# A change to a kernel

A Trainium2 kernel in raw Bass. Each change is traced through the code before it is run; then its result is given, and at the end why.

## The inputs

From the reference program:

~~~python
kernel_name = 'mk_conv_attn_hybrid_d2_conv_nchw512_r4_bd6749'
~~~

The reference program's inputs, by name, type and shape:

~~~text
x: float32 [8, 128, 56, 56]
L0_conv_qkv_w: float32 [384, 128]
L0_conv_rpb: float32 [16, 13, 13]
L0_conv_proj_w: float32 [128, 128]
L0_conv_proj_b: float32 [128]
L1_attn_Wq: float32 [128, 128]
L1_attn_bq: float32 [128]
L1_attn_Wk: float32 [128, 128]
L1_attn_bk: float32 [128]
L1_attn_Wv: float32 [128, 128]
L1_attn_bv: float32 [128]
L1_attn_Wo: float32 [128, 128]
L1_attn_bo: float32 [128]
L1_ffn_qidx: int32 [128, 128]
L1_ffn_scales: float32 [1024]
L1_ffn_W: float32 [128, 128]
~~~

## The kernel

This version passes the check below. Parts that the changes do not touch are left out, as marked.

~~~python
from contextlib import ExitStack
import numpy as np
import concourse.bass as bass
from concourse import mybir
F32 = mybir.dt.float32
BF16 = mybir.dt.bfloat16
I32 = mybir.dt.int32
ALU = mybir.AluOpType
ACT = mybir.ActivationFunctionType
AX = mybir.AxisListType
P = 128
SIDE = 56
TOK = SIDE * SIDE
BLK = 448
NBLK = TOK // BLK
KSZ = 7
NHEADS = 16
NDIM = P // NHEADS
QI, QJ = 2, 4
WI, WJ = QI + KSZ - 1, QJ + KSZ - 1
KEYS = WI * WJ
UNITS = SIDE // QJ
STRIPS = SIDE // QI
PADJ = KSZ // 2
WIDE = SIDE + 2 * PADJ
VROW = SIDE * 2
MASKED = -1.0e30
ROW_TYPES = [0, 1, 2, STRIPS - 2, STRIPS - 1]
S_BANK = [5, 5, 4]
KPAD = 96
PRIMED = 8
TURN_BANKS = [3, 4, 5, 7]
AHEADS = 8
ADIM = P // AHEADS
GH = 4
GROUPS = AHEADS // GH
CHUNKS = -(-TOK // P)
LAST = TOK - (CHUNKS - 1) * P
Q_PARTS = [0, 1, 2, 0, 1, 0]
K_PARTS = [0, 0, 0, 1, 1, 2]
ROWS = len(Q_PARTS) * ADIM
ROWSM = ROWS + 3
AUNITS = GROUPS * NBLK
ST_BANKS = 3
QCH = 4
QN = BLK // QCH
MAXES = QCH * GH * NBLK
SPREAD_AT, INVERT_AT, PROJECT_AT, UPDATE_AT, TAIL_DONE = 1, 2, 4, 5, 6
MAX_CHUNKS = 22
def max_steps(c):
    at = (c - MAX_CHUNKS) % CHUNKS
    return range(-(-MAXES * at // CHUNKS), -(-MAXES * (at + 1) // CHUNKS))
FIRST_STEPS = max_steps(0).start
def max_banks(beside):
    last, steps = {}, []
    for m in range(MAXES):
        if not beside:
            bank = m % 6
        elif m < max_steps(TAIL_DONE).start:
            bank = [3, 4, 5][m % 3]
        else:
            bank = [7, 3, 4, 5][(m - max_steps(TAIL_DONE).start) % 4]
        steps.append((bank, last.get(bank)))
        last[bank] = m
    return steps, last
def max_step(m):
    return m // (GH * NBLK), m // NBLK % GH, m % NBLK
OWN = 4
NF4 = [-1.0, -0.6961928009986877, -0.5250730514526367, -0.39491748809814453, -0.28444138169288635,
       -0.18477343022823334, -0.09105003625154495, 0.0, 0.07958029955625534, 0.16093020141124725,
       0.24611230194568634, 0.33791524171829224, 0.44070982933044434, 0.5626170039176941,
       0.7229568362236023, 1.0]
NF4_BLOCK = 16
def shape_constants():
    c = np.zeros((P, 4 * P + GH + 3), np.float32)
    p = np.arange(P)
    c[:, 0:P] = np.eye(P)
    c[:, P:2 * P] = 1.0 / P
    c[:, 2 * P:3 * P] = (p[:, None] // 4 == p[None, :] // 4) / 4.0
    c[:, 3 * P:4 * P] = p[:, None] == 32 * (p[None, :] // 32) + ADIM
    c[:, 4 * P:4 * P + GH] = (p[:, None] % 32) // NDIM == np.arange(GH)[None, :]
    c[:, 4 * P + GH] = 1e-5
    c[:, 4 * P + GH + 1] = 1.0
    return c
def window_row(strip):
    return min(max(QI * strip - KSZ // 2, 0), SIDE - WI)
def first_key(i):
    return min(max(i - KSZ // 2, 0), SIDE - KSZ)
def hybrid_block(nc, images, x, consts, qkv_wT, rpb, proj_wT, proj_b, Wq, bq, Wk, bk, Wv, bv, Wo, bo,
                 qidx, scales, WT, out):
    vT_dram = nc.dram_tensor("vT_padded", (SIDE * WIDE, P), F32, kind="Internal").ap()
    with ExitStack() as ctx:
        def sb(name, shape, dt=F32):
            return ctx.enter_context(nc.sbuf_tensor(name, shape, dt))
        def sem(name):
            return ctx.enter_context(nc.semaphore(name))
        X = sb("X", [P, TOK])
        C = sb("C", [P, consts.shape[1]])
        ident, mean_w = C[:, 0:P], C[:, P:2 * P]
        group_w, pick_sum = C[:, 2 * P:3 * P], C[:, 3 * P:4 * P]
        head_mask = C[:, 4 * P:4 * P + GH]
        eps5 = C[:, 4 * P + GH:4 * P + GH + 1]
        W_qkv = sb("W_qkv", [P, 3 * P])
        W_proj = sb("W_proj", [P, P])
        W_q, W_k, W_v = sb("W_q", [P, P]), sb("W_k", [P, P]), sb("W_v", [P, P])
        W_o = sb("W_o", [P, GROUPS, P])
        W_ffn = sb("W_ffn", [P, P])
        bias_cols = sb("bias_cols", [P, 4])
        bv_rows = sb("bv_rows", [P, P])
        nat_bias = sb("nat_bias", [P, len(ROW_TYPES), 3, KEYS])
        KP = sb("KP", [P, GROUPS, GH, TOK], BF16)
        stats = sb("stats", [P, NBLK, 6])
# ... lines 113 to 119 left out
        scale_blocks = sb("scale_blocks", [P, P // NF4_BLOCK])
        arena = sb("arena", [P, 32192])
        def part(at, n, dt=F32):
            v = arena[:, at:at + n]
            return v if dt == F32 else v.bitcast(dt)
        QP = part(0, GROUPS * GH * TOK // 2, BF16).rearrange("p (g t) -> p g t", g=GROUPS)
        q_parts = part(12800, 4704, BF16).rearrange("p (n t) -> p n t", n=3)
        k_parts = part(17504, 4704, BF16).rearrange("p (n t) -> p n t", n=3)
        VA = part(22208, 6400).rearrange("p (c h e) -> p c h e", c=CHUNKS, h=AHEADS)
        PB = [part(at, GH * BLK).rearrange("p (h t) -> p h t", h=GH) for at in (28608, 30400, 15936)]
        XN = part(28608, TOK)
        XF = part(12800, TOK)
        SD, SQ = part(0, TOK), part(3200, TOK)
        q_full, q_rest = part(22208, TOK), part(25344, TOK)
        k_full, k_rest = part(6400, TOK), part(9536, TOK)
        Qn = part(0, TOK)
        Kn = part(3136, SIDE * WIDE)
        VTs = part(6608, 28 * P).rearrange("p (c e) -> p c e", c=28)
        QB = part(10192, 2 * UNITS * 32).rearrange("p (s u e) -> p s u e", s=2, u=UNITS)
        KS = part(11088, 2 * WI * WIDE).rearrange("p (s n) -> p s n", s=2)
        SC = part(15936, 2 * UNITS * KEYS).rearrange("p (s u k) -> p s u k", s=2, u=UNITS)
        PT = part(18176, 2 * UNITS * P).rearrange("p (s u e) -> p s u e", s=2, u=UNITS)
        VP = part(21760, 2 * UNITS * P).rearrange("p (s u e) -> p s u e", s=2, u=UNITS)
        On = part(25344, TOK)
        SUMS = part(12080, 64).rearrange("p (a s n) -> p a s n", a=2, s=2)
        NM = part(12144, 32).rearrange("p (s n) -> p s n", s=2)
        PVM = part(12176, BLK)
        W_up, codes = part(1000, P), part(1200, P, I32)
        PS = ctx.enter_context(nc.psum_tensor("PS", [P, 8, 512], F32))
        weights_in = sem("weights_in")
        paced = sem("paced")
        table_filled, table_rows_in, table_cols_in = sem("table_filled"), sem("table_rows_in"), sem("table_cols_in")
        vpad_out = sem("vpad_out")
        setup_dve, setup_pool, setup_pe = sem("setup_dve"), sem("setup_pool"), sem("setup_pe")
        x_in, y_out = sem("x_in"), sem("y_out")
        block_ready = sem("block_ready")
        freed_dve, freed_act = sem("freed_dve"), sem("freed_act")
        dve_chain = sem("dve_chain")
        pads_zero = sem("pads_zero")
        rstd_in = sem("rstd_in")
        squared = sem("squared")
        normed_in = sem("normed_in")
        gn_log, gn_rstd = sem("gn_log"), sem("gn_rstd")
        gn_cols = sem("gn_cols")
        vT_out = sem("vT_out")
        keys_strip, queries_strip = sem("keys_strip"), sem("queries_strip")
        scores_in, biased, shifted, exps = sem("scores_in"), sem("biased"), sem("shifted"), sem("exps")
        turned, turned_read = sem("turned"), sem("turned_read")
        values_in = [sem("values_in0"), sem("values_in1")]
        summed, normalised = sem("summed"), sem("normalised")
        pv_in, out_strip = sem("pv_in"), sem("out_strip")
        q_split, k_split, k_rest_in = sem("q_split"), sem("k_split"), sem("k_rest_in")
        v_ones = sem("v_ones")
        parts_in = [sem("parts_in0"), sem("parts_in1")]
        max_scores, max_read = sem("max_scores"), sem("max_read")
        max_turned, shift_split, shift_in = sem("max_turned"), sem("shift_split"), sem("shift_in")
        sums_log, sums_inverse = sem("sums_log"), sem("sums_inverse")
        shift_negated = sem("shift_negated")
        row_max_in, shift_chain = sem("row_max_in"), sem("shift_chain")
        st_ready, exp_done, pv_done = sem("st_ready"), sem("exp_done"), sem("pv_done")
        attn_read, sums_spread, attn_normed, attn_proj, x_updated = (
            sem("attn_read"), sem("sums_spread"), sem("attn_normed"), sem("attn_proj"),
            sem("x_updated"))
        GN, NQ, NK, NV, PROJ, M2, V2, AQ, AK, AV, M3, V3, FFN = range(13)
        reader = {GN: "dve", NQ: "act", NK: "dve", NV: "act", PROJ: "dve", M2: "dve", V2: "act", AQ: "act",
                  AK: "act", AV: "dve", M3: "dve", V3: "act", FFN: "dve"}
        count = {s: 2 if s == GN else NBLK for s in reader}
        ready_base = {s: sum(count[t] for t in range(s)) for s in reader}
        READY = sum(count.values())
        count[GN] = 1
        freed_base = {s: sum(count[t] for t in range(s) if reader[t] == reader[s]) for s in reader}
        FREED = {e: sum(count[t] for t in reader if reader[t] == e) for e in ("dve", "act")}
        freed = {"dve": freed_dve, "act": freed_act}
        def wait_block(eng, b, stage, j):
            eng.wait_ge(block_ready, b * READY + (ready_base[stage] + j + 1))
        def wait_freed(eng, b, stage, j):
            eng.wait_ge(freed[reader[stage]], b * FREED[reader[stage]] + (freed_base[stage] + j + 1))
        def apart(eng):
            eng.sem_inc(paced, 1)
        def blk(t, j):
            return t[:, j * BLK:(j + 1) * BLK]
        def unit_index(b, unit):
            g, i, d = unit
            return b * AUNITS + (i + (g * NBLK + d))
        def columns(unit):
            g, i, d = unit
            start = i * BLK + d * BLK
            return slice(start, start + BLK) if isinstance(i, int) else bass.ds(start, BLK)
        def unit_queries(unit, h, at=0, n=BLK):
            g, i, d = unit
            start = i * (GH * BLK) + ((d * GH + h) * BLK + at)
            return slice(start, start + n) if isinstance(i, int) else bass.ds(start, n)
        def attention_units(eng, body):
            for g in range(GROUPS):
                def near(i, d):
                    k = g * NBLK + i + d
                    return (k // NBLK, k % NBLK, 0) if 0 <= k < AUNITS else None
                body({d: near(0, d) for d in (-1, 0, 1, 2)})
                with eng.Fori(1, NBLK - 2) as i:
                    body({d: (g, i, d) for d in (-1, 0, 1, 2)})
                for i in (NBLK - 2, NBLK - 1):
                    body({d: near(i, d) for d in (-1, 0, 1, 2)})
        def exp_buffer(c):
            return PB[2 if c == CHUNKS - 1 else c % 2]
        LAST_UNIT = (GROUPS - 1, NBLK - 1, 0)
        block = ctx.enter_context(nc.Block())
        @block.sync
        def _(sp):
            for s in (biased, turned_read, out_strip, pv_in, exp_done, attn_read, x_updated, pv_done):
                sp.sem_inc(s, PRIMED)
            for s in (shift_in, y_out):
                sp.sem_inc(s, 16 * PRIMED)
            def load(dst, src):
                sp.dma_start(dst, src).then_inc(weights_in, 16)
            load(C[:, :], consts)
            load(W_qkv[:, :], qkv_wT)
            load(W_proj[:, :], proj_wT)
            load(W_q[:, :], Wq)
            load(W_k[:, :], Wk)
            load(W_v[:, :], Wv)
            load(W_up, WT)
            load(codes, qidx)
            load(scale_blocks[:, :], scales.rearrange("(o n) -> o n", n=P // NF4_BLOCK))
            for n, v in enumerate((proj_b, bq, bk, bo)):
                load(bias_cols[:, n:n + 1], v.rearrange("(c o) -> c o", o=1))
            load(bv_rows[:, :], bass.AP(tensor=bv.tensor, offset=0, ap=[[0, P], [1, P]]))
            sp.wait_ge(setup_dve, 1)
            for g in range(GROUPS):
                for j in range(GH):
                    h = g * GH + j
                    load(W_o[32 * j:32 * j + ADIM, g, :], Wo[h * ADIM:(h + 1) * ADIM, :])
            stage1 = arena[:, 0:3 * 13 * WJ].rearrange("p (t r k) -> p t r k", t=3, r=13)
            sp.wait_ge(table_filled, 3)
            for t, j0 in enumerate((0, QJ, SIDE - QJ)):
                for qi in range(QI):
                    for qj in range(QJ):
# ... lines 256 to 259 left out
                        sp.dma_start(stage1[q:P:QI * QJ, t, :, at:at + KSZ],
                                     rpb[:, :, rx:rx + KSZ]).then_inc(table_cols_in, 16)
            sp.wait_ge(table_cols_in, 16 * 3 * QI * QJ)
            for r, s in enumerate(ROW_TYPES):
                for q in range(QI * QJ):
                    i = QI * s + q // QJ
                    at = first_key(i) - window_row(s)
                    ry = first_key(i) - i + KSZ - 1
                    sp.dma_start(nat_bias[q:P:QI * QJ, r, :, at * WJ:(at + KSZ) * WJ],
                                 stage1[q:P:QI * QJ, :, ry:ry + KSZ, :].rearrange("p t r k -> p t (r k)")
                                 ).then_inc(table_rows_in, 16)
            zeros = arena[0:SIDE, 400:400 + PADJ * P].rearrange("p (k e) -> p k e", k=PADJ)
            v_img = vT_dram.rearrange("(y x) c -> y x c", x=WIDE)
            sp.dma_start(v_img[:, 0:PADJ, :], zeros).then_inc(vpad_out, 16)
            sp.dma_start(v_img[:, PADJ + SIDE:WIDE, :], zeros).then_inc(vpad_out, 16)
            sp.wait_ge(vpad_out, 32)
            sp.wait_ge(table_rows_in, 16 * len(ROW_TYPES) * QI * QJ)
            xv = x.rearrange("b c y x -> b c (y x)")
            yv = out.rearrange("b c y x -> b c (y x)")
            def load_values(row, k):
                for ky in range(WI):
                    src = bass.AP(tensor=vT_dram.tensor, offset=(row + ky) * (WIDE * P),
                                  ap=[[P, WJ], [QJ * P, UNITS], [1, P]])
                    sp.dma_start(VP[ky * WJ:(ky + 1) * WJ, k, :, :], src).then_inc(values_in[k], 16)
            sp.dma_start(XF, xv[0]).then_inc(x_in, 16)
            with sp.Fori(0, images) as b:
                wait_freed(sp, b, NV, NBLK - 1)
                for r in range(2):
                    src = VTs[SIDE * r:SIDE * (r + 1), :, :]
                    dst = bass.AP(tensor=vT_dram.tensor, offset=(r * WIDE + PADJ) * P,
                                  ap=[[P, SIDE], [2 * WIDE * P, 28], [1, P]])
                    sp.dma_start(dst, src).then_inc(vT_out, 16)
                sp.wait_ge(vT_out, b * 32 + 32)
                sp.wait_ge(pads_zero, b * 3 + 3)
                load_values(window_row(0), 0)
                load_values(window_row(1), 1)
                with sp.Fori(1, STRIPS // 2 - 1) as t:
                    for k in range(2):
                        sp.wait_ge(pv_in, b * STRIPS + (t * 2 + (k - 1 + PRIMED)))
                        apart(sp)
                        load_values(t * 4 + (2 * k - 3), k)
                for k in range(2):
                    s = STRIPS - 2 + k
                    sp.wait_ge(pv_in, b * STRIPS + (s - 1 + PRIMED))
                    load_values(window_row(s), k)
                for g in range(GROUPS):
                    for part_q in range(3):
                        sp.wait_ge(q_split, b * 3 + (part_q + 1))
                        for h in range(GH):
                            c0 = (g * GH + h) * ADIM
                            for n in (n for n, m in enumerate(Q_PARTS) if m == part_q):
                                sp.dma_start(QP[n * ADIM:(n + 1) * ADIM, g, :].rearrange(
                                                 "p (i h t) -> p i h t", h=GH, t=BLK)[:, :, h, :],
                                             q_parts[c0:c0 + ADIM, part_q, :]).then_inc(parts_in[g], 16)
                    for part_k in range(3):
                        sp.wait_ge(k_split, b * 3 + (part_k + 1))
                        for h in range(GH):
                            c0 = (g * GH + h) * ADIM
                            rows = [n for n, m in enumerate(K_PARTS) if m == part_k]
                            for n in rows:
                                sp.dma_start(KP[n * ADIM:(n + 1) * ADIM, g, h, :],
                                             k_parts[c0:c0 + ADIM, part_k, :]).then_inc(parts_in[g], 16)
                for g in range(GROUPS):
                    sp.wait_ge(parts_in[g], (b + 1) * (16 * 2 * GH * len(Q_PARTS)))
                apart(sp)
                sp.dma_start(XF, xv[bass.ds((b + 1) % images, 1)].rearrange("b c t -> (b c) t")).then_inc(x_in, 16)
                def send_shift(g, i):
                    unit = (g, i, 0)
                    for n in range(3):
                        sp.wait_ge(shift_split, unit_index(b, unit) * 3 + (n + 1))
                        sp.dma_start(QP[ROWS + n:ROWS + n + 1, g, unit_queries(unit, 0, n=GH * BLK)]
                                     .rearrange("p (o t) -> p o t", t=QN), shift_parts[:, n, :]
                                     ).then_inc(shift_in, 16)
                for g in range(GROUPS):
                    with sp.Fori(0, NBLK) as i:
                        send_shift(g, i)
                for j in range(NBLK):
                    wait_freed(sp, b, FFN, j)
                    sp.dma_start(yv[bass.ds(b, 1)].rearrange("b c t -> (b c) t")[:, j * BLK:(j + 1) * BLK],
                                 blk(X, j)).then_inc(y_out, 16)
            sp.wait_ge(y_out, images * (16 * NBLK) + 16 * PRIMED)
            sp.wait_ge(x_in, (images + 1) * 16)
        @block.gpsimd
        def _(pool):
            pool.wait_ge(weights_in, 16 * 22)
            nc.gpsimd.memset(KP[96:128, :, :, :], 1.0).then_inc(setup_pool, 1)
            pool.wait_ge(setup_pool, 1)
            with pool.Fori(0, images) as b:
                nc.gpsimd.memset(Kn, 0.0).then_inc(pads_zero, 1)
                pool.wait_ge(pads_zero, b * 3 + 1)
                apart(pool)
                nc.gpsimd.memset(PT[64:96, :, :, :], 0.0).then_inc(pads_zero, 1)
                nc.gpsimd.memset(VP[64:96, :, :, :], 0.0).then_inc(pads_zero, 1)
                pool.wait_ge(pads_zero, b * 3 + 3)
                apart(pool)
                def spread_queries(tok0, k):
                    for i in range(QI):
                        src = Qn[:, bass.ds(tok0 + i * SIDE, SIDE)] if not isinstance(tok0, int) else \
                            Qn[:, tok0 + i * SIDE:tok0 + (i + 1) * SIDE]
                        dst = QB[:, k, :, :].rearrange("p u (h i j) -> p u h i j", h=GH, i=QI)[:, :, :, i, :]
                        src = src.rearrange("p (u o j) -> p u o j", o=1, j=QJ).to_broadcast([P, UNITS, GH, QJ])
                        m = head_mask.rearrange("p (o h a) -> p o h a", o=1, a=1).to_broadcast([P, UNITS, GH, QJ])
                        nc.gpsimd.tensor_tensor(dst, src, m, ALU.mult).then_inc(queries_strip, 1)
                def subtract_max(n, k):
                    pool.wait_ge(biased, (n + 1) * 6 + PRIMED)
                    m = NM[:, k, 0:UNITS].rearrange("p (u o) -> p u o", o=1).to_broadcast([P, UNITS, KEYS])
                    nc.gpsimd.tensor_tensor(SC[:, k, :, :], SC[:, k, :, :], m, ALU.add).then_inc(shifted, 1)
                def normalise(n, k):
                    pool.wait_ge(summed, n * 2 + 2)
                    r = SUMS[:, 1, k, 0:UNITS].rearrange("p (u o) -> p u o", o=1).to_broadcast([P, UNITS, KEYS])
                    nc.gpsimd.tensor_tensor(SC[:, k, :, :], SC[:, k, :, :], r, ALU.mult).then_inc(normalised, 1)
                wait_freed(pool, b, NQ, NBLK - 1)
                apart(pool)
                base = b * STRIPS
                def queries(s, k):
                    if not (isinstance(s, int) and s < 2):
                        pool.wait_ge(scores_in, base + (s - 1))
                    spread_queries(s * (QI * SIDE), k)
                queries(0, 0)
                queries(1, 1)
                with pool.Fori(0, STRIPS // 2 - 1) as t:
                    for k in range(2):
                        subtract_max(base + (t * 2 + k), k)
                        queries(t * 2 + (k + 2), k)
                        normalise(base + (t * 2 + k), k)
                for k in range(2):
                    subtract_max(base + (STRIPS - 2 + k), k)
                    normalise(base + (STRIPS - 2 + k), k)
                pool.wait_ge(q_split, b * 3 + 3)
                apart(pool)
                nc.gpsimd.memset(VA[:, 0:CHUNKS - 1, :, ADIM:32], 1.0).then_inc(v_ones, 1)
                nc.gpsimd.memset(VA[0:LAST, CHUNKS - 1, :, ADIM:32], 1.0).then_inc(v_ones, 1)
                pool.wait_ge(v_ones, b * 3 + 2)
                apart(pool)
                nc.gpsimd.memset(VA[LAST:P, CHUNKS - 1, :, :], 0.0).then_inc(v_ones, 1)
                pool.wait_ge(v_ones, b * 3 + 3)
                apart(pool)
                def split_shift(unit):
                    u = unit_index(b, unit)
                    pool.wait_ge(shift_negated, u + 1)
                    apart(pool)
                    nc.gpsimd.tensor_copy(shift_parts[:, 0, :], shift[:, 0, :]).then_inc(shift_split, 1)
                    pool.wait_ge(shift_split, u * 3 + 1)
                    nc.gpsimd.tensor_tensor(shift[:, 1, :], shift[:, 0, :], shift_parts[:, 0, :],
                                            ALU.subtract).then_inc(shift_chain, 1)
                    pool.wait_ge(shift_chain, u + 1)
                    apart(pool)
                    nc.gpsimd.tensor_copy(shift_parts[:, 1, :], shift[:, 1, :]).then_inc(shift_split, 1)
                    pool.wait_ge(shift_split, u * 3 + 2)
                    nc.gpsimd.tensor_tensor(shift_parts[:, 2, :], shift[:, 1, :], shift_parts[:, 1, :],
                                            ALU.subtract).then_inc(shift_split, 1)
                def normalise_unit(unit):
                    pool.wait_ge(sums_inverse, unit_index(b, unit) + 1)
                    nc.gpsimd.tensor_tensor(normed[:, :], tail[:, 0, :], tail[:, 1, :], ALU.mult).then_inc(attn_normed, 1)
                def attention_unit(units):
                    unit, after, before = units[0], units[1], units[-1]
                    if before is not None:
                        normalise_unit(before)
                    if after is not None:
                        split_shift(after)
                split_shift((0, 0, 0))
                attention_units(pool, attention_unit)
                normalise_unit(LAST_UNIT)
                wait_freed(pool, b, FFN, NBLK - 1)
        @block.tensor
        def _(pe):
            mm = nc.tensor.matmul
            pe.wait_ge(setup_dve, len(NF4) + 2)
            pe.wait_ge(weights_in, 16 * 22)
            pe.wait_ge(setup_pool, 1)
            mm(PS[:, 0, 0:P], normed[:, 0:P], W_up, start=True, stop=True).then_inc(setup_pe, 1)
            pe.wait_ge(setup_dve, len(NF4) + 3)
            with pe.Fori(0, images) as b:
                for n in range(2):
                    pe.wait_ge(gn_cols, b * 3 + (n + 1))
                    mm(PS[:, 7, n:n + 1], group_w, gn[:, 3 * n:3 * n + 1], start=True,
                       stop=True).then_inc(block_ready, 1)
                pe.wait_ge(gn_cols, b * 3 + 3)
                for j in range(NBLK):
                    mm(PS[:, j, 0:BLK], W_qkv[:, 0:P], blk(XN, j), start=True, stop=True).then_inc(block_ready, 1)
                for j in range(NBLK):
                    wait_freed(pe, b, NQ, j)
                    mm(PS[:, j, 0:BLK], W_qkv[:, P:2 * P], blk(XN, j), start=True, stop=True).then_inc(block_ready, 1)
# ... lines 443 to 453 left out
                def scores(n, k):
                    pe.wait_ge(keys_strip, n + 1)
                    pe.wait_ge(queries_strip, n * 2 + 2)
                    pe.wait_ge(biased, n * 6 + (PRIMED - 1))
                    apart(pe)
                    win = KS[:, k, :].rearrange("p (y x) -> p y x", x=WIDE)
                    for u in range(UNITS):
# ... lines 461 to 467 left out
                def turn(n, k):
                    pe.wait_ge(normalised, n + 1)
                    for c in range(4):
                        pe.wait_ge(turned_read, n * 4 + (c - 3 + PRIMED))
                        for u in range(4 * c, min(4 * c + 4, UNITS)):
                            m = nc.tensor.transpose(PS[0:KEYS, TURN_BANKS[c], (u % 4) * P:(u % 4 + 1) * P],
                                                    SC[:, k, u, :], ident)
                        m.then_inc(turned, 1)
                def values(n, k, visit):
                    pe.wait_ge(turned_read, n * 4 + (4 + PRIMED))
                    pe.wait_ge(out_strip, n * 3 + PRIMED)
                    pe.wait_ge(values_in[k], visit)
                    for u in range(UNITS):
                        for g in range(4):
                            m = mm(PS[32 * g:32 * g + 32, 6, 32 * u:32 * u + 32],
                                   VP[0:KPAD, k, u, 32 * g:32 * g + 32], PT[0:KPAD, k, u, 32 * g:32 * g + 32],
                                   start=True, stop=True, tile_position=(0, 32 * g))
                    m.then_inc(pv_in, 1)
                VIS = 16 * WI
# ... lines 487 to 503 left out
                def layer_norm(mean_stage, var_stage, before, visit):
                    for j in range(NBLK):
                        wait_freed(pe, b, before, j) if before is not None else None
                        mm(PS[:, j, 0:BLK], mean_w, blk(X, j), start=True, stop=True).then_inc(block_ready, 1)
                    for j in range(NBLK):
                        wait_freed(pe, b, mean_stage, j)
                        pe.wait_ge(squared, b * (2 * NBLK) + (visit * NBLK + j + 1))
                        mm(PS[:, j, 0:BLK], mean_w, blk(SQ, j), start=True, stop=True).then_inc(block_ready, 1)
# ... lines 512 to 524 left out
                               start=True, stop=True)
                    m.then_inc(block_ready, 1)
                wait_freed(pe, b, AV, NBLK - 1)
                def score_for_max(unit, m, beside):
                    q, h, j = max_step(m)
                    u = unit_index(b, unit)
                    bank, read = max_banks(beside)[0][m]
                    if read is not None:
                        pe.wait_ge(max_read, u * MAXES + (read + 1))
                    elif beside and bank != 7:
                        second = isinstance(unit[1], int) and unit == (0, 1, 0)
                        last = max_banks(not second)[1][bank]
                        pe.wait_ge(max_read, u * MAXES + (last + 1 - MAXES))
                    mm(PS[0:QN, bank, 0:BLK], QP[0:ROWS, unit[0], unit_queries(unit, h, q * QN, QN)],
                       KP[0:ROWS, unit[0], h, j * BLK:(j + 1) * BLK], start=True, stop=True).then_inc(max_scores, 1)
                def turn_maxima(unit):
                    pe.wait_ge(row_max_in, unit_index(b, unit) + 1)
                    apart(pe)
                    nc.tensor.transpose(PS[0:GH * QCH, 7, 0:QN], row_max[0:QN, :],
                                        ident[0:QN, 0:QN]).then_inc(max_turned, 1)
                def spread(unit):
                    pe.wait_ge(attn_read, unit_index(b, unit) + (1 + PRIMED))
                    pe.wait_ge(x_updated, unit_index(b, unit) + PRIMED)
                    mm(PS[:, 7, 0:BLK], pick_sum, tail[:, 0, :], start=True, stop=True).then_inc(sums_spread, 1)
                def project(unit):
                    pe.wait_ge(attn_normed, unit_index(b, unit) + 1)
                    mm(PS[:, 7, 0:BLK], W_o[:, unit[0], :], normed[:, :], start=True,
                       stop=True).then_inc(attn_proj, 1)
                def weigh(unit, c):
                    e = unit_index(b, unit)
                    pe.wait_ge(exp_done, e * (GH * CHUNKS) + (GH * c + GH + PRIMED))
                    if c == 0:
                        pe.wait_ge(attn_read, e + PRIMED)
                    for h in range(GH):
                        m = mm(PS[32 * h:32 * h + 32, 6, 0:BLK], VA[:, c, unit[0] * GH + h, :],
                               exp_buffer(c)[:, h, :], start=(c == 0), stop=(c == CHUNKS - 1),
                               tile_position=(0, 32 * h))
                    m.then_inc(pv_done, 1)
                def attention_unit(units):
                    unit, after, before = units[0], units[1], units[-1]
                    e = unit_index(b, unit)
                    g = unit[0]
                    def scores_turned(c, h):
                        n = LAST if c == CHUNKS - 1 else P
                        at = c * GH + h
                        pe.wait_ge(exp_done, e * (GH * CHUNKS) + ((at + 1 - ST_BANKS if at else 0) + PRIMED))
                        if n < P:
                            apart(pe)
                        mm(PS[0:n, at % ST_BANKS, 0:BLK], KP[0:ROWSM, g, h, c * P:c * P + n],
                           QP[0:ROWSM, g, unit_queries(unit, h)], start=True, stop=True).then_inc(st_ready, 1)
                    for c in range(CHUNKS):
                        later = units[1 if c < MAX_CHUNKS else 2]
                        steps = list(max_steps(c)) if later is not None else []
                        if c == MAX_CHUNKS and later is not None and later[0] != g:
                            pe.wait_ge(parts_in[later[0]], (b + 1) * (16 * 2 * GH * len(Q_PARTS)))
                        if c == TAIL_DONE and before is not None and after is not None:
                            pe.wait_ge(x_updated, e + PRIMED)
                            apart(pe)
                        def maxima(n):
                            for m in steps[:n]:
                                score_for_max(later, m, True)
                            del steps[:n]
                        maxima(1)
                        if c == 0:
                            pe.wait_ge(shift_in, (e + 1) * (16 * 3) + 16 * PRIMED)
                        for h in range(GH):
                            scores_turned(c, h)
                            if h == 1 and c > 0:
                                weigh(unit, c - 1)
                            elif h == 1 and before is not None:
                                weigh(before, CHUNKS - 1)
                            maxima(1)
                        maxima(len(steps))
                        if c == SPREAD_AT and before is not None:
                            spread(before)
                        if c == PROJECT_AT and before is not None:
                            project(before)
                        if c == MAX_CHUNKS and after is not None:
                            turn_maxima(after)
                pe.wait_ge(parts_in[0], (b + 1) * (16 * 2 * GH * len(Q_PARTS)))
                for m in range(MAXES):
                    score_for_max((0, 0, 0), m, False)
                for m in range(FIRST_STEPS):
                    score_for_max((0, 1, 0), m, True)
                turn_maxima((0, 0, 0))
                pe.wait_ge(v_ones, b * 3 + 3)
                attention_units(pe, attention_unit)
                weigh(LAST_UNIT, CHUNKS - 1)
                spread(LAST_UNIT)
                project(LAST_UNIT)
                pe.wait_ge(x_updated, b * AUNITS + (AUNITS + PRIMED))
                layer_norm(M3, V3, None, 1)
                for j in range(NBLK):
                    wait_freed(pe, b, V3, j)
                    pe.wait_ge(normed_in, b * (2 * NBLK) + (NBLK + j + 1))
                    mm(PS[:, j, 0:BLK], W_ffn[:, :], blk(XN, j), start=True, stop=True).then_inc(block_ready, 1)
                wait_freed(pe, b, FFN, NBLK - 1)
        @block.scalar
        def _(act):
            nc.scalar.preload_act_table_set("natural_log_exp_and_others")
            act.wait_ge(weights_in, 16 * 22)
            with act.Fori(0, images) as b:
                wait_block(act, b, GN, 1)
                nc.scalar.activation(gn[:, 7:8], PS[:, 7, 1:2], ACT.Ln, bias=eps5).then_inc(gn_log, 1)
                act.wait_ge(gn_log, b + 1)
                nc.scalar.activation(gn[:, 8:9], gn[:, 7:8], ACT.Exp, scale=-0.5).then_inc(gn_rstd, 1)
                for j in range(NBLK):
                    wait_block(act, b, NQ, j)
                    nc.scalar.activation(blk(Qn, j), PS[:, j, 0:BLK], ACT.Copy,
                                         scale=float(NDIM) ** -0.5).then_inc(freed_act, 1)
                for j in range(NBLK):
                    wait_block(act, b, NV, j)
                    nc.scalar.activation(VTs[0:VROW, 4 * j:4 * j + 4, :].rearrange("p c e -> p (c e)"),
                                         PS[0:VROW, j, :], ACT.Copy).then_inc(freed_act, 1)
                base = b * STRIPS
                wait_freed(act, b, NK, NBLK - 1)
                act.wait_ge(pads_zero, b * 3 + 3)
                def keys(n, row, k, first):
                    if not first:
                        act.wait_ge(scores_in, n - 1)
                    src = Kn[:, bass.ds(row * WIDE, WI * WIDE)] if not isinstance(row, int) else \
                        Kn[:, row * WIDE:(row + WI) * WIDE]
                    nc.scalar.activation(KS[:, k, :], src, ACT.Copy).then_inc(keys_strip, 1)
                def exponentials(n, k):
                    act.wait_ge(shifted, n + 1)
                    v = SC[:, k, :, :].rearrange("p u k -> p (u k)")
                    nc.scalar.activation(v, v, ACT.Exp).then_inc(exps, 1)
                def read_turned(n, k):
                    for c in range(4):
                        act.wait_ge(turned, n * 4 + (c + 1))
                        if c == 0:
                            act.wait_ge(pv_in, n + (PRIMED - 1))
                        u0, u1 = 4 * c, min(4 * c + 4, UNITS)
                        nc.scalar.activation(PT[0:KEYS, k, u0:u1, :].rearrange("p u e -> p (u e)"),
                                             PS[0:KEYS, TURN_BANKS[c], 0:(u1 - u0) * P], ACT.Copy).then_inc(turned_read, 1)
# ... lines 660 to 676 left out
                def layer_norm(mean_stage, var_stage):
                    for j in range(NBLK):
                        wait_freed(act, b, mean_stage, j)
                        nc.scalar.activation(blk(SQ, j), blk(XN, j), ACT.Square).then_inc(squared, 1)
                    for j in range(NBLK):
                        wait_block(act, b, var_stage, j)
                        nc.scalar.activation(blk(SD, j), PS[:, j, 0:BLK], ACT.Ln, bias=eps5).then_inc(freed_act, 1)
                        wait_freed(act, b, var_stage, j)
                        nc.scalar.activation(blk(SD, j), blk(SD, j), ACT.Exp, scale=-0.5).then_inc(rstd_in, 1)
# ... lines 686 to 692 left out
                wait_freed(act, b, AK, NBLK - 1)
                nc.scalar.activation(k_parts[:, 0, :], k_full, ACT.Copy).then_inc(k_split, 1)
                act.wait_ge(k_rest_in, b + 1)
                nc.scalar.activation(k_parts[:, 1, :], k_rest, ACT.Copy).then_inc(k_split, 1)
                def negate_maxima(unit):
                    u = unit_index(b, unit)
                    act.wait_ge(max_turned, u + 1)
                    act.wait_ge(shift_in, u * (16 * 3) + 16 * PRIMED)
                    nc.scalar.activation(shift[:, 0, :], PS[0:GH * QCH, 7, 0:QN], ACT.Copy,
                                         scale=-1.0).then_inc(shift_negated, 1)
                def read_sums(unit):
                    u = unit_index(b, unit)
                    act.wait_ge(pv_done, u * CHUNKS + (CHUNKS + PRIMED))
                    act.wait_ge(x_updated, u + PRIMED)
                    nc.scalar.activation(tail[:, 0, :], PS[:, 6, 0:BLK], ACT.Copy).then_inc(attn_read, 1)
                def invert_sums(unit):
                    u = unit_index(b, unit)
                    act.wait_ge(sums_spread, u + 1)
                    nc.scalar.activation(tail[:, 1, :], PS[:, 7, 0:BLK], ACT.Ln).then_inc(sums_log, 1)
                    act.wait_ge(sums_log, u + 1)
                    nc.scalar.activation(tail[:, 1, :], tail[:, 1, :], ACT.Exp, scale=-1.0).then_inc(sums_inverse, 1)
                def attention_unit(units):
                    unit, after, before = units[0], units[1], units[-1]
                    e = unit_index(b, unit)
                    for c in range(CHUNKS):
                        n = LAST if c == CHUNKS - 1 else P
                        if c == INVERT_AT and before is not None:
                            invert_sums(before)
                        if c == MAX_CHUNKS + 1 and after is not None:
                            negate_maxima(after)
                        for h in range(GH):
# ... lines 724 to 727 left out
                            nc.scalar.activation(exp_buffer(c)[0:n, h, :], PS[0:n, at % ST_BANKS, 0:BLK],
                                                 ACT.Exp, scale=float(ADIM) ** -0.5).then_inc(exp_done, 1)
                            if c == 0 and h == 1 and before is not None:
                                read_sums(before)
# ... lines 732 to 737 left out
        def _(dve):
            V = nc.vector
# ... lines 740 to 744 left out
            w, term = normed[:, 0:P], tail[:, 0, 0:P]
            for k, value in enumerate(NF4):
                V.tensor_scalar(term, codes, float(k), value, ALU.is_equal, ALU.mult).then_inc(dve_chain, 1)
                dve.wait_ge(dve_chain, k + 1)
# ... lines 749 to 757 left out
            V.tensor_copy(W_ffn[:, :], PS[:, 0, 0:P]).then_inc(setup_dve, 1)
            dve.wait_ge(table_rows_in, 16 * len(ROW_TYPES) * QI * QJ)
            dve.wait_ge(vpad_out, 32)
            with dve.Fori(0, images) as b:
                chain = [0]
                def own(ins, alone=False):
                    ins.then_inc(dve_chain, 1)
                    chain[0] += 1
                    dve.wait_ge(dve_chain, b * OWN + (len(NF4) + chain[0]))
                    if alone:
                        apart(dve)
                dve.wait_ge(x_in, b * 16 + 16)
                for j in range(NBLK):
# ... lines 771 to 782 left out
                k_img = Kn.rearrange("p (y x) -> p y x", x=WIDE)
                rows = BLK // SIDE
                for j in range(NBLK):
                    wait_block(dve, b, NK, j)
                    V.tensor_copy(k_img[:, rows * j:rows * (j + 1), PADJ:PADJ + SIDE],
                                  PS[:, j, 0:BLK].rearrange("p (y x) -> p y x", x=SIDE)).then_inc(freed_dve, 1)
                base = b * STRIPS
# ... lines 790 to 802 left out
                def sum_up(n, k):
                    dve.wait_ge(exps, n + 1)
                    V.tensor_reduce(SUMS[:, 0, k, 0:UNITS], SC[:, k, :, :], AX.X, ALU.add).then_inc(summed, 1)
                    dve.wait_ge(summed, n * 2 + 1)
                    V.reciprocal(SUMS[:, 1, k, 0:UNITS], SUMS[:, 0, k, 0:UNITS]).then_inc(summed, 1)
# ... lines 808 to 820 left out
                ROW = QI * SIDE
# ... lines 822 to 841 left out
                def layer_norm(mean_stage, var_stage, visit):
                    for j in range(NBLK):
                        wait_block(dve, b, mean_stage, j)
                        V.tensor_tensor(blk(XN, j), blk(X, j), PS[:, j, 0:BLK], ALU.subtract).then_inc(freed_dve, 1)
                    for j in range(NBLK):
                        dve.wait_ge(rstd_in, b * (2 * NBLK) + (visit * NBLK + j + 1))
                        V.tensor_tensor(blk(XN, j), blk(XN, j), blk(SD, j), ALU.mult).then_inc(normed_in, 1)
                layer_norm(M2, V2, 0)
                wait_freed(dve, b, AQ, NBLK - 1)
                def split_step(ins, n):
                    ins.then_inc(q_split, 1)
                    dve.wait_ge(q_split, b * 3 + n)
# ... lines 854 to 856 left out
                V.tensor_tensor(q_parts[:, 2, :], q_rest, q_parts[:, 1, :], ALU.subtract).then_inc(q_split, 1)
                dve.wait_ge(k_split, b * 3 + 1)
                V.tensor_tensor(k_rest, k_full, k_parts[:, 0, :], ALU.subtract).then_inc(k_rest_in, 1)
                dve.wait_ge(k_split, b * 3 + 2)
                V.tensor_tensor(k_parts[:, 2, :], k_rest, k_parts[:, 1, :], ALU.subtract).then_inc(k_split, 1)
                for j in range(NBLK):
                    wait_block(dve, b, AV, j)
                    m = min(4, CHUNKS - 4 * j)
                    n = LAST if m == 1 else P
                    V.tensor_tensor(VA[0:n, 4 * j:4 * j + m, :, 0:ADIM],
                                    PS[0:n, j, 0:m * P].rearrange("p (c h e) -> p c h e", c=m, h=AHEADS),
                                    bv_rows[0:n, :].rearrange("p (o h e) -> p o h e", o=1, h=AHEADS)
                                    .to_broadcast([n, m, AHEADS, ADIM]), ALU.add).then_inc(freed_dve, 1)
                def take_max(unit, m, beside):
                    q, h, j = max_step(m)
                    dve.wait_ge(max_scores, unit_index(b, unit) * MAXES + (m + 1))
                    V.tensor_reduce(block_max[0:QN, h * QCH + q, j:j + 1], PS[0:QN, max_banks(beside)[0][m][0], 0:BLK],
                                    AX.X, ALU.max).then_inc(max_read, 1)
                def row_maxima(unit):
                    dve.wait_ge(max_read, (unit_index(b, unit) + 1) * MAXES)
                    V.tensor_reduce(row_max[0:QN, :], block_max[0:QN, :, :], AX.X, ALU.max).then_inc(row_max_in, 1)
                    dve.wait_ge(row_max_in, unit_index(b, unit) + 1)
                def update_x(unit):
                    dve.wait_ge(attn_proj, unit_index(b, unit) + 1)
                    xb = X[:, columns(unit)]
                    if unit[0] == 0:
                        ins = V.scalar_tensor_tensor(out=xb, in0=PS[:, 7, 0:BLK], scalar=bias_cols[:, 3:4],
                                                     in1=xb, op0=ALU.add, op1=ALU.add)
                    else:
                        ins = V.tensor_tensor(xb, xb, PS[:, 7, 0:BLK], ALU.add)
                    ins.then_inc(x_updated, 1)
                def attention_unit(units):
                    unit, after, before = units[0], units[1], units[-1]
                    for c in range(CHUNKS):
                        if before is not None and c == UPDATE_AT:
                            update_x(before)
                        if c == MAX_CHUNKS and after is not None:
                            row_maxima(after)
                        later = units[1 if c < MAX_CHUNKS else 2]
                        for m in max_steps(c) if later is not None else ():
                            take_max(later, m, True)
                for m in range(MAXES):
                    take_max((0, 0, 0), m, False)
# ... lines 900 to 910 left out
def kernel(x, L0_conv_qkv_w, L0_conv_rpb, L0_conv_proj_w, L0_conv_proj_b, L1_attn_Wq, L1_attn_bq, L1_attn_Wk,
# ... lines 912 to 922 left out
    for name, a in args.items():
        a = np.ascontiguousarray(a)
        arrays[f"in_{name}"] = a
        aps[name] = nc.dram_tensor(f"in_{name}", a.shape, mybir.dt.from_np(a.dtype), kind="ExternalInput").ap()
    aps["out"] = nc.dram_tensor("out_y", arrays["in_x"].shape, F32, kind="ExternalOutput").ap()
# ... lines 928 to 931 left out
~~~

## The check

Each version is built for the chip and then run in the instruction-level simulator with its race detector on. The run must end, and the outputs must be finite and agree with the reference within bounds. A version can fail by a data race, a semaphore race, a deadlock, NaN or inf, wrong values, a read of memory that it has not written, or a refusal by the build. The simulator fills memory that was never written with NaN and refuses most reads of bytes that still belong to an earlier tile.

## Change 1, to the kernel above

~~~diff
--- before.py
+++ after.py
@@ -45,7 +45,7 @@
 QCH = 4
 QN = BLK // QCH
 MAXES = QCH * GH * NBLK
-SPREAD_AT, INVERT_AT, PROJECT_AT, UPDATE_AT, TAIL_DONE = 1, 2, 4, 5, 6
+SPREAD_AT, INVERT_AT, PROJECT_AT, UPDATE_AT, TAIL_DONE = 1, 1, 3, 4, 5
 MAX_CHUNKS = 22
 def max_steps(c):
     at = (c - MAX_CHUNKS) % CHUNKS
~~~

### Trace

1. The diff has one hunk, on the constants line. SPREAD_AT stays 1, INVERT_AT goes 2 to 1, PROJECT_AT 4 to 3, UPDATE_AT 5 to 4, and TAIL_DONE 6 to 5. These touch PS bank 7, `tail`, `normed`, the semaphores sums_spread, sums_log, sums_inverse, attn_normed, attn_proj and x_updated, and the bank choice in `max_banks`. Apart from that bank choice, no shape, buffer or operand changes.

2. The derived numbers. CHUNKS = 25, LAST = 64, MAXES = 4*4*7 = 112. `max_steps(22)` is 0..4 and `max_steps(0)` starts at 14, so FIRST_STEPS is unchanged. `max_steps(TAIL_DONE)` was range(41, 46) and is now range(36, 41). Bank 7 therefore first takes a maximum at m = 36, which falls in chunk 5.

3. Can m = 36 overwrite bank 7 while the tail of `before` still uses it? At c = 5 PE runs `pe.wait_ge(x_updated, e + PRIMED)` ahead of `maxima(1)`. For e = 1 that is 9, meaning that unit 0's update has completed and bank 7 has been read. In unit 0 `before` is None; the last user of bank 7 is `turn_maxima`, read by `negate_maxima`. The c = 0 wait on shift_in (48 + 128) follows shift_negated through Pool and the DMAs, so that read is over.

4. Do the bank histories still match? From m = 36 the cycle is 7, 3, 4, 5, so the last uses are 7 at 108, 3 at 109, 4 at 110 and 5 at 111. The next unit's first use of 3, 4 or 5 waits on max_read through the same `last` dictionary, and `take_max` on DVE calls `max_banks` too. `turn_maxima` waits for row_max_in, which stands behind all 112 max_read increments, so m = 108 in bank 7 has been read. The banks agree on both engines.

5. Does the earlier update fit? DVE runs `update_x(before)` at the start of chunk 4, waiting for attn_proj. PE issues `project` at the end of chunk 3. The maxima of chunk 3 need only DVE reads that precede `update_x` in its stream, so this pair makes no cycle by itself.

6. Now INVERT_AT against SPREAD_AT, both 1. On ACT, `if c == INVERT_AT and before is not None: invert_sums(before)` stands before the `for h in range(GH)` loop of chunk 1. It begins with `act.wait_ge(sums_spread, u + 1)`. On PE, `if c == SPREAD_AT ...: spread(before)` stands after that chunk's four `scores_turned` calls. Can PE get through those four calls without any chunk 1 exponential?

7. The wait in `scores_turned` is, for at > 0, `exp_done >= e*100 + (at + 1 - 3) + 8`, with at = 4c + h. For chunk 1:
   - h = 0, at = 4: two exponentials of this unit.
   - h = 1, at = 5: three; then `weigh(unit, 0)` needs four.
   - h = 2, at = 6: four.
   - h = 3, at = 7: five.

   ACT gives four in chunk 0, and the fifth is chunk 1, h = 0, which it issues only after `invert_sums`.

8. Take the first unit with a `before`: unit (0, 1, 0), e = 1, u = 0. ACT finishes exponentials 0..3, so exp_done stands at 100 + 4 + 8 = 112. In chunk 0 it also runs `read_sums`, whose pv_done comes from `weigh(before, 24)` at PE's c = 0, h = 1, so that step completes. At chunk 1 ACT waits for sums_spread >= 1. PE reaches at = 7 and waits for exp_done >= 113. The only printed increment of sums_spread is in `spread`, behind that PE wait and not primed; the 113th exp_done is behind the ACT wait.

9. Could the primed 8 or another engine break this? The wait includes PRIMED, so the 8 gives no slack. The Trainium skill's page on the TensorEngine lets only LDWEIGHTS pull ahead while MATMULs stay in program order, and its PSUM page calls ScalarE's queue strict FIFO; neither engine can jump its wait. With INVERT_AT = 2, ACT would give eight exponentials first, and chunk 1 needs five. Lines 724 to 727 of ACT's `attention_unit` are left out; they precede an exponential inside the h loop, after `invert_sums`, so in chunk 1 they do not supply the missing increment ahead of ACT's wait.

10. Unit 0 runs through, since its `before` is None; bank 7 is ordered by steps 3 and 4, so no earlier race is seen. In the next unit ACT holds on sums_spread and PE on exp_done in a closed cycle, on every schedule. DVE, Pool and sync then starve. The forecast is a hang in the second attention unit of the first image.

Verdict before the run: it deadlocks (chance of passing: 2 in 100).

### Result

The version deadlocked.

~~~text
DeadlockException: Deadlock detected!
simulate(): machine quiescent with 11 timeline(s) still parked — deadlock:
  Core 0: PE waits for ACT, ACT waits for PE.
  The program has branches, so an instruction said to be still to come may never run.
  Core 0: PE is stuck at I-3605 (Matmult, kernel.py:573): exp_done (Sem154) is 112 and must be >= 113. ACT I-10875 (Activation, kernel.py:728) adds 1 on each pass of its loop, and ACT is stuck in that loop at I-11399; 799 more instructions would add to it.
  Core 0: ACT is stuck at I-11399 (Activation, kernel.py:711): sums_spread (Sem157) is 0 and must be >= 1. PE I-3616 (Matmult, kernel.py:548) would add 1, but comes 5 instructions after I-3605, where PE is stuck; 7 more instructions would add to it.
  Core 0: DVE is stuck at I-16567 (TensorReduce, kernel.py:873): max_scores (Sem143) is 246 and must be >= 247. PE I-1993 (Matmult, kernel.py:538) adds 1 on each pass of its loop, and PE is stuck in tha
~~~

## Trying a fix

Steps 6 to 8 found it: PE's exp_done 112 against 113 and ACT's sums_spread 0 against 1 form the cycle set off by INVERT_AT = 1. The spread must precede chunk 1's scores; SPREAD_AT = 0 supplies that and keeps all four moved values.

~~~diff
--- before.py
+++ after.py
@@ -46,5 +46,5 @@
 QN = BLK // QCH
 MAXES = QCH * GH * NBLK
-SPREAD_AT, INVERT_AT, PROJECT_AT, UPDATE_AT, TAIL_DONE = 1, 1, 3, 4, 5
+SPREAD_AT, INVERT_AT, PROJECT_AT, UPDATE_AT, TAIL_DONE = 0, 1, 3, 4, 5
 MAX_CHUNKS = 22
 def max_steps(c):
~~~

PE now issues `spread(before)` at the end of chunk 0, needing only attn_read, which ACT's `read_sums` gives after h = 1 of that chunk. Hence sums_spread arrives before ACT's chunk 1. The new risk is an earlier write of bank 7, but chunk 0's shift_in wait puts `negate_maxima` before it, and chunk 0's maxima use banks 3 to 5. No count changes; a hidden fault in a left-out line remains the main risk. Chance of passing: 93 in 100.

The patched version passed the check.

The pass confirms that spreading one chunk earlier removes the cycle; the patched version was not run on a chip. It cures the fault and keeps the four moved values, giving up PE's freedom to issue chunk 1's h = 0 score, and the maxima around it, before `read_sums`; the h = 1 score already waits for a third exponential, which ACT issues after `read_sums`. "Needing only attn_read" is false: `spread` also waits for x_updated. "Must precede chunk 1's scores" is too strong: before the h = 3 score is enough. INVERT_AT = 2 would also break the cycle.

## Why change 1 failed

The deciding rule, from the code and confirmed by the message, is that a cycle closes when each engine's wait stands ahead of the increment the other needs. Equal chunk indices hid this, because ACT inverts ahead of its chunk's body and PE spreads behind it. Before the change, the index gap of one put a whole chunk of exponentials ahead of ACT's wait.

A chip would hang too (not run): by the skill pages ScalarE's queue is strict FIFO and MATMULs stay in program order.

The trace in hindsight. The forecast was right, and steps 6 to 8 decided it.

Step 2 is false in one number: "was range(41, 46)". `max_steps(6)` has at = 9, so it ends at ceil(1120 / 25) = 45 and is range(41, 45). The new range(36, 41) is correct, and the finding does not use the old one.

Step 9 noted left-out ACT lines but did not rest on them. The result settles that they supply no missing increment. The patched version keeps TAIL_DONE at 5, PROJECT_AT at 3 and UPDATE_AT at 4, and its pass agrees with steps 3 to 5.

To carry over. When a change moves a stage to another chunk index in loops on two engines, check on which side of the chunk's body each engine runs its stage, and count the producer's waits up to its increment against what the consumer has issued before its own wait.
